# A change to a kernel

A Trainium2 kernel in Tile for eight cores. Each change is traced through the code before it is run; then its result is given, and at the end why.

## The reference

~~~python
import numpy as np
import jax
import jax.numpy as jnp
def _softmax(x, axis=-1):
    return jax.nn.softmax(x, axis=axis)
def _gelu(x):
    return jax.nn.gelu(x, approximate=True)
def _silu(x):
    return jax.nn.silu(x)
def _sigmoid(x):
    return jax.nn.sigmoid(x)
def _layernorm(x, axis=-1, eps=1e-5):
    m = jnp.mean(x, axis=axis, keepdims=True)
    v = jnp.var(x, axis=axis, keepdims=True)
    return (x - m) / jnp.sqrt(v + eps)
def _scatter_add(tgt, idx, src, axis=0):
    return tgt.at[idx].add(src)
def _segment_sum(src, seg, n):
    return jax.ops.segment_sum(src, seg, n)
kernel_name = 'mk_rec_standalone_d1_rec_18f4fe'
def setup_float32(seed: int = 0):
    np.random.seed(seed)
    _w = jnp.asarray
    def _rec_inputs():
        import jax
        import jax.numpy as jnp
        _rk = jax.random.key(0)
        r_inputs = 7.22013e-05 + 1.00017 * jax.random.normal(jax.random.fold_in(_rk, 1), (4096, 32, 64), jnp.float32)
        return r_inputs
    r_inputs = _rec_inputs()
    def _L0_rec_setup():
        import jax, jax.numpy as jnp
        import numpy as np
        key = jax.random.key(0)
        k1, k2 = jax.random.split(key)
        B, F, D = (4096, 32, 64)
        P = F * (F - 1) // 2
        inputs = jax.random.normal(k1, (B, F, D), dtype=jnp.float32)
        W = jax.random.normal(k2, (P, D, D), dtype=jnp.float32) * 0.05
        return {'inputs': inputs, 'W': W}
    _L0_rec_all = _L0_rec_setup()
    _L0_rec_in = {k: v for k, v in _L0_rec_all.items() if k in ('W', )}
    del _L0_rec_all
    return {
        "r_inputs": r_inputs,
        "L0_rec_W": _L0_rec_in["W"],
    }
def reference_float32(r_inputs, L0_rec_W):
    import jax
    import jax.numpy as jnp
    def _L0_rec_ref(inputs, W):
        import jax, jax.numpy as jnp
        import numpy as np
        F = inputs.shape[1]
        idx_i, idx_j = np.triu_indices(F, k=1)
        vi = inputs[:, idx_i, :]
        vj = inputs[:, idx_j, :]
        vidots = jnp.einsum('bpd,pde->bpe', vi, W)
        return vidots * vj
    y = _L0_rec_ref(r_inputs, L0_rec_W)
    return y
def setup_inputs():
    return {k: jnp.asarray(v).astype(jnp.bfloat16) for k, v in setup_float32(0).items()}
def reference(**inputs):
    out = reference_float32(**{k: v.astype(jnp.float32) for k, v in inputs.items()})
    return jax.tree.map(lambda v: v.astype(jnp.bfloat16), out)
~~~

## The kernel

This version passes the check below.

~~~python
from concourse import mybir, masks
import concourse.bass as bass
from concourse.libnrt import PhysicalAddress
from concourse.replica_groups import get_dma_mask_from_physical, logical_to_physical_core_id
Pool = mybir.EngineType.Pool
ORDERED = {mybir.EngineType.PE, mybir.EngineType.DVE, mybir.EngineType.Activation, mybir.EngineType.SP}
MULT = mybir.AluOpType.mult
F, D, NP = 32, 64, 496
GROUP = 1024
NG = 4
CMAX = 32 * D
CBIG = 34 * D
FIRST = (8, 12)
I0 = 23
J0 = I0 + 1
NT = F - I0
LOCAL = (0, 4, 7, 5, 6)
def input_shard_spec():
    return {}
def pair_off(i):
    return sum(F - 1 - q for q in range(i))
def w_off(i):
    return sum(F - 1 - q for q in range(i % 2, i, 2))
def segments(c0, c1):
    out = []
    for i in range(F - 1):
        a, b = pair_off(i) * D, pair_off(i + 1) * D
        lo, hi = max(a, c0), min(b, c1)
        if lo < hi:
            out.append((i, lo, hi))
    return out
def chunk_list(g):
    if g == 0:
        sizes = [(q, q) for q in FIRST] + [(CMAX // D, CBIG // D)] * 13 + [(24, CBIG // D)]
        assert [sum(c) for c in zip(*sizes)] == [pair_off(I0), NP]
    else:
        sizes = [(32, 32)] * 15 + [(16, 16)]
        assert sum(a for a, _ in sizes) == NP
    res, p = [], [0, 0]
    for size in sizes:
        res.append(tuple((a * D, (a + q) * D) for a, q in zip(p, size)))
        p = [a + q for a, q in zip(p, size)]
    return res
def kernel(tc, ins, outs):
    nc = tc.nc
    dt = mybir.dt.bfloat16
    f32 = mybir.dt.float32
    x = ins["r_inputs"][:, :, :].rearrange("b f d -> b (f d)")
    w = ins["L0_rec_W"]
    out = outs[0][:, :, :].rearrange("b q e -> b (q e)")
    with (
        tc.sbuf_pool(name="const", bufs=1) as cpool,
        tc.sbuf_pool(name="xp", bufs=2) as xpool,
        tc.sbuf_pool(name="xt", bufs=1) as xtpool,
        tc.sbuf_pool(name="st", bufs=2) as spool,
        tc.sbuf_pool(name="rb", bufs=3) as rpool,
        tc.psum_pool(name="ps", bufs=3) as ppool,
        tc.psum_pool(name="pt", bufs=2) as tpool,
    ):
        ident = cpool.tile([128, 128], dt, name="ident")
        masks.make_identity(nc, ident[:])
        wsb = cpool.tile([128, 256 * D], dt, name="wsb")
        xs0 = xpool.tile([128, 3, F * D], dt, name="xs")
        xs1 = xpool.tile([128, 3, F * D], dt, name="xs")
        xbuf = {0: xs0, 1: xs1}
        xflat = xs1[:].rearrange("p s c -> p (s c)")
        place = {0: 9, 4: 8, 7: 7, 6: 6, 5: 5}
        xlocal = {b: xflat[:, k * NT * D:(k + 1) * NT * D] for b, k in place.items()}
        act = nc.scalar
        def load_w(i, q0=0, q1=None, eng=nc.sync):
            n = (F - 1 - i if q1 is None else q1) - q0
            po = pair_off(i) + q0
            wo = w_off(i) + q0
            dst = wsb[(i % 2) * 64:(i % 2) * 64 + 64, wo * D:(wo + n) * D]
            eng.dma_start(
                out=dst.rearrange("d (p e) -> d p e", e=D),
                in_=w[po:po + n, :, :].rearrange("p d e -> d p e"),
            )
        act.dma_start(out=xlocal[0], in_=x[0:128, I0 * D:F * D])
        span = pair_off(F - 1) * D - pair_off(I0) * D
        free = w_off(F - 1) * D - 4 * span
        wlocal = wsb[0:64, free - span:free]
        def load_wlocal(i0, i1, eng=nc.sync):
            p0, p1, q = pair_off(i0), pair_off(i1), pair_off(I0)
            eng.dma_start(
                out=wlocal[:, (p0 - q) * D:(p1 - q) * D].rearrange("d (p e) -> d p e", e=D),
                in_=w[p0:p1, :, :].rearrange("p d e -> d p e"),
            )
        load_wlocal(J0, J0 + 2, act)
        pid = nc.partition_id()
        def load_x(g, s, f0=0, f1=F, eng=nc.sync):
            row = g * GROUP + (pid // 2 if s == 0 else pid % 4 + 3 if s == 1 else 7) * 128
            eng.dma_start(out=xbuf[g][:, s, f0 * D:f1 * D], in_=x[bass.ds(row, 128), f0 * D:f1 * D])
        def transpose_x(xs, xT, s, m0, m1, copy=nc.scalar.copy):
            pt = tpool.tile([128, 8 * 128], dt, name="pt")
            for m in range(m0, m1):
                q = m - m0
                nc.tensor.transpose(pt[:, q * 128:(q + 1) * 128], xs[:, s, m * 128:(m + 1) * 128], ident[:])
            copy(xT[:, s, m0 * 128:m1 * 128], pt[:, 0:(m1 - m0) * 128])
        def compute(xs, xT, s, st, sc, c0, c1):
            for i, slo, shi in segments(c0, c1):
                h = (i % 2) * 64
                base = pair_off(i) * D
                for lo in range(slo, shi, 1024):
                    hi = min(lo + 1024, shi)
                    ps = ppool.tile([128, 1024], f32, name="ps")
                    for b in range(lo, hi, 512):
                        e = min(b + 512, hi)
                        wc = w_off(i) * D + b - base
                        nc.tensor.matmul(
                            ps[:, b - lo:e - lo],
                            xT[h:h + 64, s, (i // 2) * 128:(i // 2 + 1) * 128],
                            wsb[h:h + 64, wc:wc + e - b],
                            start=True, stop=True,
                        )
                    xc = (i + 1) * D + lo - base
                    nc.vector.tensor_tensor(
                        st[:, sc + lo - c0:sc + hi - c0], ps[:, 0:hi - lo], xs[:, s, xc:xc + hi - lo], MULT
                    )
        def on(s):
            return tc.If(pid > 0 if s == 0 else (pid + 7) % 8 < 3 if s == 1 else pid == 1)
        def local_transpose(xT, b, i0=I0, i1=F - 1, copy=act.copy):
            pt = tpool.tile([128, 8 * 128], dt, name="pt")
            n = (i1 - i0) * 128
            for q in range(i1 - i0):
                nc.tensor.transpose(pt[0:64, q * 128:(q + 1) * 128], xlocal[b][:, (i0 + q - I0) * D:(i0 + q + 1 - I0) * D], ident[:])
            k = (LOCAL.index(b) * (F - 1 - I0) + i0 - I0) * 128
            copy(xT[:].rearrange("p s c -> p (s c)")[0:64, k:k + n], pt[0:64, 0:n])
        def local_compute(xT, b, dst, banks):
            ps = ppool.tile([128, 1024], f32, name="ps")
            muls = []
            for k, bank in enumerate(banks):
                p = k * 512
                for i in bank:
                    n = (F - 1 - i) * D
                    lc = (pair_off(i) - pair_off(I0)) * D
                    t = (LOCAL.index(b) * (F - 1 - I0) + i - I0) * 128
                    xflatT = xT[:].rearrange("p s c -> p (s c)")
                    nc.tensor.matmul(
                        ps[:, p:p + n], xflatT[0:64, t:t + 128], wlocal[:, lc:lc + n], start=True, stop=True
                    )
                    muls.append((lc, p, (i + 1 - I0) * D, n))
                    p += n
            for lc, p, xc, n in muls:
                nc.vector.tensor_tensor(dst[:, lc:lc + n], ps[:, p:p + n], xlocal[b][:, xc:xc + n], MULT)
        def local_store(b, dst, i0=I0, i1=F - 1):
            c0, c1 = pair_off(i0) * D, pair_off(i1) * D
            lc = pair_off(I0) * D
            nc.sync.dma_start(out=out[b * 128:b * 128 + 128, c0:c1], in_=dst[:, c0 - lc:c1 - lc])
        def receive_tiles():
            near = rpool.tile([128, 3 * CMAX], dt, name="near")
            mid = rpool.tile([128, CBIG + 2 * CMAX], dt, name="mid")
            far = rpool.tile([128, 2 * CBIG], dt, name="far")
            return near, mid, far
        def local_load(b, n=1):
            k = place[b]
            nc.sync.dma_start(
                out=xflat[:, k * NT * D:(k + n) * NT * D].rearrange("p (b c) -> p b c", c=NT * D),
                in_=x[b * 128:(b + n) * 128, I0 * D:F * D].rearrange("(b p) c -> p b c", p=128),
            )
        def local_part(xT, dst):
            b0, b1, b2, b3, b4 = LOCAL
            mid_i = J0 + 2
            banks = (((J0,), (J0 + 1,)), ((J0 + 2,), (J0 + 3,)), ((J0 + 4, J0 + 5, J0 + 6),))
            with tc.If(pid == 0):
                load_wlocal(mid_i, F - 1)
                local_load(b1)
                local_load(b2)
                local_load(b3)
                local_load(b4)
                load_wlocal(I0, J0)
                local_transpose(xT, b0, J0, mid_i, nc.vector.tensor_copy)
                local_transpose(xT, b0, mid_i, F - 1)
                local_compute(xT, b0, dst[b0], banks[0][0:1])
                local_compute(xT, b0, dst[b0], banks[0][1:2])
                local_compute(xT, b0, dst[b0], banks[1])
                local_transpose(xT, b1, I0, mid_i, nc.vector.tensor_copy)
                local_compute(xT, b0, dst[b0], banks[2])
                local_transpose(xT, b1, mid_i, F - 1)
                for b, ahead in ((b1, b2), (b2, b3), (b3, b4), (b4, None)):
                    local_compute(xT, b, dst[b], banks[0])
                    if ahead is not None:
                        local_transpose(xT, ahead, I0, mid_i)
                    local_compute(xT, b, dst[b], banks[1])
                    if ahead is not None:
                        local_transpose(xT, ahead, mid_i, F - 1)
                    local_compute(xT, b, dst[b], banks[2])
                local_transpose(xT, b0, I0, J0)
                for b in LOCAL:
                    local_compute(xT, b, dst[b], ((I0,),))
        with tc.manual_schedule(engines=ORDERED):
            w_done = 1
            rounds = 0
            dst = {}
            plan = {
                0: [(0, J0, J0 + 1), (0, J0 + 1, J0 + 2), (0, J0 + 2, J0 + 4), (0, J0 + 4), "f", (4, J0, J0 + 2), "n0", (4, J0 + 2, J0 + 4), (4, J0 + 4), "m0", "m", "n1", "n2", (7, J0)],
                1: ["f", "n0", "m0", "m", (5, J0), "n1", "n2"],
                2: ["f0", "f1", "n0", (0, I0, J0), (4, I0, J0), (7, I0, J0), (5, I0, J0), (6,), "n1", "n2", "m0", "m1", "m2"],
            }
            for g in range(NG):
                chunks = chunk_list(g)
                xT = xtpool.tile([128, 3, 16 * 128], dt, name="xT")
                xs = xbuf[g]
                if g == 0:
                    fa = FIRST[0] + 1
                    p0, p1 = FIRST[0], sum(FIRST)
                    with on(0):
                        load_x(0, 0, 0, fa)
                        load_w(0, 0, p0)
                        load_w(0, p0, p1)
                        load_x(0, 0, fa, F)
                    dst = {b: wsb[:, free + k * span:free + (k + 1) * span] for k, b in enumerate(LOCAL[1:])}
                    dst[LOCAL[0]] = xflat[:, 0:span]
                    local_part(xT, dst)
                    warm = cpool.tile([128, 1], dt, name="warm")
                    act.copy(warm[:], ident[:, 0:1])
                m_done = 0
                for ci, (few, many) in enumerate(chunks):
                    n, big = few[1] - few[0], many[1] - many[0]
                    start = g == 0 and ci < len(FIRST)
                    st = spool.tile([128, CBIG + 2 * CMAX], dt, name="st")
                    at = (0, CBIG, CBIG + CMAX)
                    last_i = segments(*many)[-1][0]
                    m_want = 1 if g == 0 and ci == 0 else min(16, 4 * (ci + 1))
                    assert m_want > last_i // 2
                    w_want = 1 + ci if start else min(F - 1, max(last_i + 3, 2 * ci + 1))
                    def head(s):
                        if g == 0 and ci == 0 and s:
                            if s == 1:
                                load_x(0, s, 0, fa, act)
                            load_x(0, s, fa if s == 1 else 0, F, act)
                        m = m_done
                        while m < m_want:
                            e = min(m + 8, m_want)
                            transpose_x(xs, xT, s, m, e, nc.vector.tensor_copy if m == 0 and start else act.copy)
                            m = e
                        if g == 0 and s == 0 and ci > 0:
                            for i in range(w_done, w_want):
                                load_w(i, eng=act)
                    def tail(s):
                        if ci == 7 + s and g + 1 < NG:
                            if s == 0 and g > 0:
                                xbuf[g + 1] = xpool.tile([128, 3, F * D], dt, name="xs")
                            load_x(g + 1, s, eng=act)
                    if few == many:
                        for s in range(3):
                            with on(s):
                                head(s)
                                compute(xs, xT, s, st, at[s], *few)
                                tail(s)
                        if g == 0 and ci == 0:
                            with on(0):
                                load_w(0, p1, eng=act)
                    else:
                        with on(0):
                            head(0)
                            tail(0)
                        with tc.If(pid == 1):
                            compute(xs, xT, 0, st, at[0], *few)
                        with tc.If(pid > 1):
                            compute(xs, xT, 0, st, at[0], *many)
                        with tc.If((pid + 7) % 8 < 3):
                            head(1)
                            tail(1)
                            compute(xs, xT, 1, st, at[1], *few)
                        with tc.If(pid == 1):
                            head(2)
                            tail(2)
                            compute(xs, xT, 2, st, at[2], *few)
                    m_done = max(m_done, m_want)
                    w_done = max(w_done, w_want)
                    near, mid, far = receive_tiles()
                    rounds += 1
                    with tc.collective(
                        replica_groups=[list(range(8))], shared_outs=[near[:], mid[:], far[:]], sems=4,
                        alternate_barrier_sems=True, stream=rounds % 2,
                    ) as cc:
                        near_sem, more_sem, mid_sem, far_sem = cc.sems
                        for arm in tc.SwitchCoreId([Pool], n=128):
                            rank = arm.logical % 8
                            base = arm.logical - rank
                            pas = [PhysicalAddress.from_phys(logical_to_physical_core_id(base + r)) for r in range(8)]
                            mask = [get_dma_mask_from_physical(p.phys, pas[0].phys) for p in pas]
                            cnt = [bin(m).count("1") for m in mask]
                            def send(dst, src, sem):
                                cc.remote_dma(dst, src, remote_sem=sem, pid=pas[0].pnc, routing_id=pas[0].rid,
                                              dma_engine_mask=mask[rank])
                            if rank == 0:
                                cc.wait_entry_barrier(synchronizes=[])
                                cc.wait_inc(near_sem, cnt[1], acquire=[near[:, 0:CMAX]])
                                cc.wait_inc(more_sem, 2 * cnt[1], acquire=[near[:, CMAX:]])
                                cc.wait_inc(mid_sem, 2 * (cnt[2] + cnt[3]), acquire=[mid[:]])
                                cc.wait_inc(far_sem, sum(cnt[4:]), acquire=[far[:]])
                            elif rank == 1:
                                for s in range(3):
                                    send(near[:, s * CMAX:s * CMAX + n], st[:, at[s]:at[s] + n],
                                         near_sem if s == 0 else more_sem)
                            elif rank < 4:
                                a = (rank - 2) * 64
                                send(mid[a:a + 64, 0:big], st[a:a + 64, 0:big], mid_sem)
                                m = at[rank - 1]
                                send(mid[:, m:m + n], st[:, at[1]:at[1] + n], mid_sem)
                            else:
                                a = (rank % 2) * 64
                                f = (rank // 2 - 2) * CBIG
                                send(far[a:a + 64, f:f + big], st[a:a + 64, 0:big], far_sem)
                    with tc.If(pid == 0):
                        slots = {
                            "f0": (far, 0, 2, many), "f1": (far, CBIG, 3, many), "n0": (near, 0, 0, few),
                            "m0": (mid, 0, 1, many), "n1": (near, CMAX, 4, few), "n2": (near, 2 * CMAX, 7, few),
                            "m1": (mid, at[1], 5, few), "m2": (mid, at[2], 6, few),
                        }
                        for what in plan.get(rounds - 1, ("f0", "f1", "n0", "n1", "n2", "m0", "m1", "m2")):
                            if what in slots:
                                buf, k, bt, (c0, c1) = slots[what]
                                r0 = g * GROUP + bt * 128
                                parts = 2 if c1 - c0 > CMAX // 2 else 1
                                step = (c1 - c0) // parts
                                for a in range(0, c1 - c0, step):
                                    nc.sync.dma_start(
                                        out=out[r0:r0 + 128, c0 + a:c0 + a + step], in_=buf[:, k + a:k + a + step]
                                    )
                            elif what in ("f", "m"):
                                buf, k, pitch, bt, (c0, c1) = (
                                    (far, 0, CBIG, 2, many) if what == "f" else (mid, at[1], CMAX, 5, few)
                                )
                                nc.sync.dma_start(
                                    out=out[bt * 128:(bt + 2) * 128, c0:c1].rearrange("(b p) c -> p b c", p=128),
                                    in_=buf[:, k:k + 2 * pitch].rearrange("p (b c) -> p b c", c=pitch)[:, :, 0:c1 - c0],
                                )
                            else:
                                local_store(what[0], dst[what[0]], *what[1:])
~~~

## The check

Each version is built for the chip and then run in the instruction-level simulator with its race detector on. The run must end, and the outputs must be finite and agree with the reference within bounds. A version can fail by a data race, a semaphore race, a deadlock, NaN or inf, wrong values, a read of memory that it has not written, or a refusal by the build. The simulator fills memory that was never written with NaN and refuses most reads of bytes that still belong to an earlier tile. Tile gives a tile its slot at its first write; tiles of one tag take their slots in the order in which the code first writes them, while other ready work may be reordered; a deadlock over slots is found when the kernel is built.

## Change 1, to the kernel above

~~~diff
--- before.py
+++ after.py
@@ -223,7 +223,7 @@
                     last_i = segments(*many)[-1][0]
                     m_want = 1 if g == 0 and ci == 0 else min(16, 4 * (ci + 1))
                     assert m_want > last_i // 2
-                    w_want = 1 + ci if start else min(F - 1, max(last_i + 3, 2 * ci + 1))
+                    w_want = 1 if g == 0 and ci == 0 else min(F - 1, max(last_i + 3, 2 * ci + 2))
                     def head(s):
                         if g == 0 and ci == 0 and s:
                             if s == 1:
@@ -234,9 +234,11 @@
                             e = min(m + 8, m_want)
                             transpose_x(xs, xT, s, m, e, nc.vector.tensor_copy if m == 0 and start else act.copy)
                             m = e
-                        if g == 0 and s == 0 and ci > 0:
-                            for i in range(w_done, w_want):
-                                load_w(i, eng=act)
+                    def want_w():
+                        if ci == 0:
+                            load_w(0, p1, eng=act)
+                        for i in range(w_done, w_want):
+                            load_w(i, eng=act)
                     def tail(s):
                         if ci == 7 + s and g + 1 < NG:
                             if s == 0 and g > 0:
@@ -248,25 +250,28 @@
                                 head(s)
                                 compute(xs, xT, s, st, at[s], *few)
                                 tail(s)
-                        if g == 0 and ci == 0:
+                        if g == 0:
                             with on(0):
-                                load_w(0, p1, eng=act)
+                                want_w()
                     else:
-                        with on(0):
+                        with tc.If(pid == 1):
+                            for s in range(3):
+                                head(s)
+                                compute(xs, xT, s, st, at[s], *few)
+                        with tc.If(pid > 1):
                             head(0)
-                            tail(0)
-                        with tc.If(pid == 1):
-                            compute(xs, xT, 0, st, at[0], *few)
-                        with tc.If(pid > 1):
                             compute(xs, xT, 0, st, at[0], *many)
-                        with tc.If((pid + 7) % 8 < 3):
+                        with tc.If((pid + 6) % 8 < 2):
                             head(1)
-                            tail(1)
                             compute(xs, xT, 1, st, at[1], *few)
-                        with tc.If(pid == 1):
-                            head(2)
-                            tail(2)
-                            compute(xs, xT, 2, st, at[2], *few)
+                        if w_want > w_done or ci == 7:
+                            with on(0):
+                                want_w()
+                                tail(0)
+                        for s in (1, 2):
+                            if ci == 7 + s:
+                                with on(s):
+                                    tail(s)
                     m_done = max(m_done, m_want)
                     w_done = max(w_done, w_want)
                     near, mid, far = receive_tiles()
~~~

### Trace

1. Hunks, in order.
 - `w_want`: now 1 only at g 0, ci 0, otherwise `min(F - 1, max(last_i + 3, 2 * ci + 2))`. It steers which W rows get written into `wsb`.
 - `head`: the `load_w` loop is removed. A new `want_w()` holds it, plus `load_w(0, p1, eng=act)` at ci 0.
 - `few == many` arm: at g 0, `want_w()` runs in its own `on(0)` block after the three computes.
 - else arm: core 1 does head and compute for s 0..2 in one If. Cores above 1 do head(0) and the many compute. `(pid + 6) % 8 < 2` does slot 1. `want_w()` and `tail(0)` follow the computes, and tails 1 and 2 run only at ci 8 and 9. Pool tags touched: `pt`, `ps`, `st`, and also `xT`, `wsb` and `xs`. No collective semaphore is edited.

2. Core predicates. Does the new split cover the old work? `(pid + 7) % 8 < 3` held for pid 1, 2, 3. `(pid + 6) % 8 < 2` holds for pid 2 and 3, and pid 1 now does slots 0, 1, 2 in its own If. Core 0 enters none of them. Each core still fills `st` at offsets 0, `CBIG`, `CBIG + CMAX` as its sends read them: rank 1 three times `n`, ranks 2 and 3 `big` and then `n` at `at[1]`, the rest `big`. Coverage is unchanged.

3. Slots. In the pid == 1 block the order is `pt` for slot 0, `ps` for slot 0, then slots 1 and 2. Each `pt` is read by its copy immediately and each `ps` by its `tensor_tensor`, so with 2 and 3 slots no later tile is needed before an earlier one is released. `st` is first written in that block, then by the pid > 1 block, and read by the collective after both. No cycle of slots appears.

4. Transposes before compute. `m_want` is `min(16, 4 * (ci + 1))`: 12 at ci 2, 16 from ci 3. `head(s)` still precedes `compute` for each s on each participating core, so `xT[h:h + 64, s, ...]` is written before use. The slowest case, ci 1, has `m_want` 8 and last_i 0. This closes.

5. Tails. At ci 7, `w_want > w_done or ci == 7` lets `tail(0)` through under `on(0)`. At ci 8 and 9 the loop over (1, 2) admits `tail(1)` and `tail(2)` under `on(1)` and `on(2)`. In g 0, `load_x(1, s)` goes to `xs1`; core 0, whose `xs1` carries `xlocal`, is excluded by all three predicates. For g above 0 the first arm calls `tail(s)` as before. All x loads for group 1 remain.

6. W loads have moved from before the compute to after it, so chunk ci may use only rows below the `w_want` of chunk ci - 1. Does the lookahead always cover last_i?
 First trips: ci 0 covers pairs 0..7 of i 0; `load_w(0, 0, p0)` wrote those. Afterwards `want_w` loads pairs 20..30 of i 0. ci 1 uses pairs 8..19, written by `load_w(0, p0, p1)`; then w_want is max(0 + 3, 4) = 4, so rows 1, 2, 3 load. ci 2 many covers pairs 20..53; pair_off(1) is 31 and pair_off(2) is 61, so last_i is 1, below 4. Then w_want is 6.

7. The middle. Many ends are 20 + 34(ci - 1). Relevant pair_off values: 4:118, 8:220, 11:286, 13:325, 17:391, 19:418, 23:460.
 - ci 4 ends at 122: last_i 4, rows below 8 present.
 - ci 7 ends at 224: last_i 8, rows below 14 present.
 - ci 10 ends at 326: last_i 13, rows below 20 present.
 - ci 12 ends at 394: last_i 17, rows below 24 present.
 - ci 13 ends at 428: last_i 19, rows below 26 present.
 - ci 14 ends at 462: last_i 23, rows below 28 present.
 All close.

8. The last trip. `chunk_list(0)` has 2 + 13 + 1 = 16 entries, so the last is ci 15, with few 436..459 and many 462..495. pair_off(30) is 495 and pair_off(31) is 496, so many has last_i 30 and needs row 30. After ci 14, w_want is min(31, max(23 + 3, 2 * 14 + 2)) = 30. Its loop is range(28, 30), which loads rows 28 and 29. Row 30 is first named at ci 15, where w_want is min(31, max(33, 32)) = 31 and range(30, 31) calls `load_w(30)`. That call sits under `want_w()` after `with tc.If(pid > 1):` has already issued `compute(xs, xT, 0, st, at[0], *many)`.

9. Could those bytes have another writer? Row 30 is even: h is 0 and w_off(30) is 31 + 29 + ... + 3 = 255, so the operand is `wsb[0:64, 255 * 64:256 * 64]`. Row 29 is odd and goes to partitions 64..127, and row 28 ends at column 255 * 64. The regions `wlocal` and `dst` end at w_off(31) = 240 columns of D, and are written only under pid == 0. `wsb` comes from a pool with one buffer and is allocated once. Thus no writer reaches these 64 columns on cores 2..7 before the matmul. Tile's dependency tracking follows code order: the later DMA becomes a write after the read, and cannot feed it.

10. What follows from the read. The matmul for i 30 has `start=True`, a moving operand of 64 columns and 64 partitions, all from never-written SBUF. The simulator fills such memory with NaN. The products give NaN in `ps`, `tensor_tensor` carries it to the last 64 columns of `st`, and the send puts it in `mid` or `far`. Core 0 stores pair 495 of batch tiles 1, 2 and 3 among others to `out`. The bytes do not belong to an earlier tile, so the refusal of stale tile bytes is not what triggers; NaN arises in the matmul itself.

11. Core 1 at ci 15 takes few, ending at pair 460, last_i 22, so it is fine. Groups 1 to 3 read row 30 after the ci 15 load and are also fine. A possible race with that late load: its write of row 30 follows the matmul's read under Tile's tracking of accesses, so no unordered pair is seen.

12. Build legality. `want_w` uses existing DMA shapes on the scalar queue, row 30 being one pair of 64 columns, as in the version before. No new operand reaches PSUM from GpSimd or DMA.

13. Weighing. One fault is certain on every schedule: at g 0, ci 15, cores 2..7 multiply by W row 30 before anything writes it. The bytes hold the NaN fill, so the forecast is NaN appearing on the way and in the outputs. An explicit report of a never-written read is the near alternative naming of the same fault. No earlier deadlock, race or build refusal was found.

Verdict before the run: it produces NaN or inf (chance of passing: 3 in 100).

### Result

The version read memory that it had not written, or went out of bounds.

~~~text
concourse.bass_interp.WorkerFailure: Worker process crashed during simulation: 3 (exit code 1), 5 (exit code 1), 7 (exit code 1), 8 (exit code 1)
Worker 3 raised RuntimeError: Attempt to read data for sbuf tensor wsb_120 (id: 7) accessed memory that's uninitialized
(The other workers' errors are in this exception's `raised`, and on stderr.)
~~~

## Trying a fix

Step 8 found it: the uninitialized `wsb_120` read is row 30, read at ci 15 before `load_w(30)`. The rewritten `w_want` ends ci 14 at 30. A repair must reach 31 there; `2 * ci + 3` does, keeping loads after computes.

~~~diff
--- before.py
+++ after.py
@@ -224,5 +224,5 @@
                     m_want = 1 if g == 0 and ci == 0 else min(16, 4 * (ci + 1))
                     assert m_want > last_i // 2
-                    w_want = 1 if g == 0 and ci == 0 else min(F - 1, max(last_i + 3, 2 * ci + 2))
+                    w_want = 1 if g == 0 and ci == 0 else min(F - 1, max(last_i + 3, 2 * ci + 3))
                     def head(s):
                         if g == 0 and ci == 0 and s:
~~~

After ci 13 `w_want` is 29, after ci 14 it is 31, so rows 29 and 30 load before the last computes. At ci 15 nothing is left to load, and ci 7 still admits `tail(0)`. Every earlier bound only grows, and each row still loads once into the same columns. The remaining risk is a slot, race or ordering fault in the regrouped arms that the early crash hid; none shows in the code. Chance of passing: 91 in 100.

The patched version passed the check.

The run confirms that row 30 is in place by ci 15 and shows no second fault; the patched version was not run on a chip. The patch cures the fault and gives up only some lateness of the W loads. By the code, deriving `w_want` from the next chunk's `many` would serve as well. The forecast's "Every earlier bound only grows" is inexact: at ci 0 `w_want` stays 1.

## Why change 1 failed

Once `want_w()` follows the computes, code order lets a chunk read only rows below the previous chunk's `w_want`. Before the change, `head(0)` loaded up to the chunk's own bound first. By the code's order a chip would be harmed too (not run): in group 0, pair 495 of batch tiles 1, 2 and 3 would come from bytes not yet loaded.

The trace in hindsight. The cause was found, but the failure named was wrong: the run stopped at the read, and no NaN in an output was reported. Step 8 decided the cause; its numbers recount correctly.

Step 10 is false in "NaN arises in the matmul itself": the message shows the read of uninitialized `wsb` refused. Step 13 repeats it in "the forecast is NaN appearing on the way and in the outputs". Step 10 is also inexact in "the last 64 columns of `st`": pair 495 falls in columns 33 * D to 34 * D, the last of the `big` columns that are sent, while `st` is 98 * D wide; the finding does not rest on it.

Step 9 is false in "are written only under pid == 0": `load_wlocal(J0, J0 + 2, act)` stands outside any If and runs on every core. It writes columns 68 * D to 81 * D, far below 255 * D, so the finding stands.

Step 4 is inexact in "The slowest case, ci 1": the margin of `m_want` over `last_i // 2` is smallest, 1, at ci 0 and ci 15 of group 0, and is 8 at ci 1. The assert holds at both, so its conclusion stands.

The result settles the doubt over how the never-written read is reported.

To carry over. When prefetch loads are moved from before a compute to after it, check for every trip, the last above all, that the previous trip's bound exceeds the largest index this trip reads. Here a bound built from the current chunk's `last_i` and `ci` missed the final jump of `last_i` from 23 to 30.
